# A change to a kernel

A Trainium2 kernel in raw Bass. Each change is traced through the code before it is run; then its result is given, and at the end why.

## The inputs

From the reference program:

~~~python
kernel_name = 'mk_adj_resnorm_d1_adj_r2_e5d22d'
_drawn_inputs = setup_inputs
def setup_inputs(seed: int=0):
    np.random.seed(seed)
    _w = jnp.asarray
    def _rec_inputs():
        import jax
        import jax.numpy as jnp
        _gk = jax.random.key(seed)
        x = 0.0002141 + 1 * jax.random.normal(jax.random.fold_in(_gk, 1), (128, 64, 384), jnp.float32)
        _a = jax.random.bernoulli(jax.random.fold_in(_gk, 2), 0.125, (128, 64, 64))
        _a = jnp.logical_or(_a, jnp.swapaxes(_a, -1, -2))
        _a = jnp.logical_or(_a, jnp.eye(64, dtype=bool))
        adj = _a.astype(jnp.int32)
        return (x, adj)
    x, adj = _rec_inputs()
    def _L0_gnn_setup():
        import jax, jax.numpy as jnp
        import numpy as np
        B, S, HID, DEP, DS, NTYPES = (8, 128, 384, 64, 384, 45)
        NEG = -1000000000.0
        key = jax.random.key(seed)
        ks = jax.random.split(key, 10)
        sc = lambda fan_in: 1.0 / np.sqrt(fan_in)
        return {'h': jax.random.normal(ks[0], (B, S, HID), dtype=jnp.float32), 'dep_type_matrix': jax.random.randint(ks[1], (B, S, S), 0, NTYPES), 'dep_emb_table': jax.random.normal(ks[2], (NTYPES, DEP), dtype=jnp.float32), 'W1_w': jax.random.normal(ks[3], (HID + DEP, DS), dtype=jnp.float32) * sc(HID + DEP), 'W1_b': jnp.zeros((DS,), dtype=jnp.float32), 'W2_w': jax.random.normal(ks[4], (HID + DEP, DS), dtype=jnp.float32) * sc(HID + DEP), 'W2_b': jnp.zeros((DS,), dtype=jnp.float32), 'gcn_w': jax.random.normal(ks[5], (HID, HID), dtype=jnp.float32) * sc(HID), 'gcn_b': jnp.zeros((HID,), dtype=jnp.float32), 'Wo_w': jax.random.normal(ks[6], (DS, HID), dtype=jnp.float32) * sc(DS), 'Wo_b': jnp.zeros((HID,), dtype=jnp.float32)}
    _L0_gnn_all = _L0_gnn_setup()
    _L0_gnn_in = {k: v for k, v in _L0_gnn_all.items() if k in ('dep_emb_table', 'W1_w', 'W1_b', 'W2_w', 'W2_b', 'gcn_w', 'gcn_b', 'Wo_w', 'Wo_b')}
    del _L0_gnn_all
    return {'x': x, 'adj': adj, 'L0_gnn_dep_emb_table': _L0_gnn_in['dep_emb_table'], 'L0_gnn_W1_w': _L0_gnn_in['W1_w'], 'L0_gnn_W1_b': _L0_gnn_in['W1_b'], 'L0_gnn_W2_w': _L0_gnn_in['W2_w'], 'L0_gnn_W2_b': _L0_gnn_in['W2_b'], 'L0_gnn_gcn_w': _L0_gnn_in['gcn_w'], 'L0_gnn_gcn_b': _L0_gnn_in['gcn_b'], 'L0_gnn_Wo_w': _L0_gnn_in['Wo_w'], 'L0_gnn_Wo_b': _L0_gnn_in['Wo_b']}
def setup_inputs(seed=0):
    import zlib
    import numpy as np
    out = dict(_drawn_inputs(seed))
    spreads = {'L0_gnn_W1_b': (0.0, 0.1),
     'L0_gnn_W2_b': (0.0, 0.1),
     'L0_gnn_gcn_b': (0.0, 0.1),
     'L0_gnn_Wo_b': (0.0, 0.1)}
    factors = {}
    for name, (base, spread) in spreads.items():
        noise = np.random.default_rng([zlib.crc32(name.encode()), seed]).standard_normal(out[name].shape)
        drawn = base * np.exp(spread * noise) if base else spread * noise
        out[name] = jnp.asarray(drawn.astype(out[name].dtype))
    for name, factor in factors.items():
        out[name] = (out[name] * factor).astype(out[name].dtype)
    return out
~~~

## The kernel

This version passes the check below. Parts that the changes do not touch are left out, as marked.

~~~python
from contextlib import ExitStack
import concourse.bass as bass
from concourse import mybir
F32 = mybir.dt.float32
F32R = mybir.dt.float32r
I32 = mybir.dt.int32
ALU = mybir.AluOpType
ACT = mybir.ActivationFunctionType
AX_X = mybir.AxisListType.X
AX_XY = mybir.AxisListType.XY
P = 128
NEG = 1.0e9
EPS = 1e-5
WARM_UP = 3
def gnn_layernorm_kernel(nc, x, x_t, adj, adj_t, edge, biases, w1_t, w2_t, gcn_w, wo_w, wo_b, out):
    HID, TOKENS = x_t.shape
    NODES = adj.shape[2]
    EDIM, NTYPES = edge.shape[0], edge.shape[1] - 2 * HID
    C = HID // P
    PAIRS = 4
    GT = PAIRS * P
    GROUPS = TOKENS // GT
    HALVES = PAIRS // 2
    HW = HID + 2
    MIX = PAIRS * NODES
    LAST = GROUPS - 1
# ... lines 27 to 36 left out
    with ExitStack() as ctx:
        def sb(name, shape, dt=F32):
            return ctx.enter_context(nc.sbuf_tensor(name, shape, dt))
        def sem(name):
            return ctx.enter_context(nc.semaphore(name))
        ident = sb("ident", [P, P])
# ... lines 43 to 48 left out
        b1_sb, b2_sb, gb_sb = (bias_sb[:, n * C:(n + 1) * C] for n in range(3))
# ... lines 50 to 61 left out
        wo_hi = sb("wo_hi", [P, C, HID], F32R)
# ... lines 63 to 70 left out
        hg_sb = sb("hg_sb", [P, 2, PAIRS, HID + 1])
        srow = sb("srow", [P, PAIRS])
        rel = sb("rel", [P, PAIRS, NODES])
        nmax = sb("nmax", [P, PAIRS])
        prob = sb("prob", [P, PAIRS, NODES])
        psum_row = sb("psum_row", [P, PAIRS])
        rsum = sb("rsum", [P, PAIRS])
        attn = sb("attn", [P, C, P])
        weights = sb("weights", [P, PAIRS, NODES])
        at_sb = sb("at_sb", [P, MIX])
        hs_sb = sb("hs_sb", [P, C, GT])
        hs_hi = sb("hs_hi", [P, C, GT], F32R)
        hs_lo = sb("hs_lo", [P, C, GT], F32R)
        y_sb = sb("y_sb", [P, 2, PAIRS, HID])
        stats = sb("stats", [P, PAIRS, 6])
        mv = sb("mv", [P, 3 * PAIRS, 2])
        veps = sb("veps", [P, 3 * PAIRS])
        mhalf = sb("mhalf", [P, 3 * PAIRS])
        eps_sb = sb("eps_sb", [P, 3 * PAIRS])
        rstd = sb("rstd", [P, 3 * PAIRS])
# ... lines 91 to 96 left out
        ones = sb("ones", [P, 1])
# ... lines 98 to 109 left out
        banks = ctx.enter_context(nc.psum_tensor("banks", [P, 8, 512], F32))
        bank = [banks[:, i, :] for i in range(8)]
        PROJ_BANK = [bank[4], bank[2], bank[3]]
        MIX_BANK = ((6, 6, 4), (7, 7, 5))
        VALUE_BANK = bank[1:5]
        score = bank[0]
        M_BANK = bank[5:8]
        PROJ0_BANK = bank[5:8]
        C_BANK = bank[3], bank[4]
        edge_loaded = [sem(f"edge_loaded{i}") for i in range(2)]
        emb_ready = sem("emb_ready")
        bias_loaded = sem("bias_loaded")
        w12_loaded = [sem(f"w12_loaded{c}") for c in range(C)]
        gcn_loaded = sem("gcn_loaded")
        wob_loaded = sem("wob_loaded")
        wo_loaded = sem("wo_loaded")
        xt0_loaded = sem("xt0_loaded")
        xt_loaded = [sem(f"xt_loaded{i}") for i in range(2)]
        x_loaded = [sem(f"x_loaded{i}") for i in range(2)]
# ... lines 129 to 132 left out
        rowmax_ready = sem("rowmax_ready")
        rowmax_mm = sem("rowmax_mm")
        allmax_ready = sem("allmax_ready")
        general_ready = sem("general_ready")
        ident_zero = sem("ident_zero")
        ident_ready = sem("ident_ready")
        warm_zero = sem("warm_zero")
        ones_ready = sem("ones_ready")
        c_mm = sem("c_mm")
        c12_sb_ready = sem("c12_sb_ready")
        c2_ready = sem("c2_ready")
        c1_ready = sem("c1_ready")
        xt0_hi = sem("xt0_hi")
        xt0_lo = sem("xt0_lo")
        m_mm = sem("m_mm")
        m_hi_ready = sem("m_hi_ready")
        m_lo_ready = sem("m_lo_ready")
        rk_mm = sem("rk_mm")
        rk_ready = sem("rk_ready")
# ... lines 152 to 163 left out
        hg_ready = sem("hg_ready")
        srow_ready = sem("srow_ready")
        masked = sem("masked")
        expd = sem("expd")
        normed = sem("normed")
        turn_mm = sem("turn_mm")
        at_ready = sem("at_ready")
        mix_begun = sem("mix_begun")
        mix_mm = sem("mix_mm")
        hsr = sem("hsr")
        hshi = sem("hshi")
        hslo = sem("hslo")
        out_mm = sem("out_mm")
        added = sem("added")
        statd = sem("statd")
        aggrd = sem("aggrd")
        veps_ready = sem("veps_ready")
        rstd_ready = sem("rstd_ready")
        y_ready = sem("y_ready")
# ... lines 183 to 213 left out
        def is_general(eng):
            eng.wait_ge(general_ready, 1)
            return eng.value_load(general[0:1, 0:1], min_val=0, max_val=1) > 0
        def f32(ap):
            return ap.bitcast(F32)
        def out_bank(g, q):
            if static(g, LAST - 2) and HALVES <= q:
                return bank[q - 1]
            if static(g, LAST - 1):
                return bank[(3, 1, 2, 3)[q]]
            if static(g, LAST):
                return bank[q + 1]
            return bank[(5, 6, 7, 1)[q]]
        def column(g, q):
            return q + PAIRS * max(g - (LAST - 2), 0) if isinstance(g, int) else q
        def x_home(g, slot):
            if static(g, LAST):
                return xt_sb[:, 0].rearrange("p c t -> p (c t)").rearrange("p (q d) -> p q d", d=HID)
            return x_sb[:, slot]
        def hs_home(g):
            return (xt_hi[:, 0], xt_lo[:, 0]) if static(g, LAST - 1) else (hs_hi, hs_lo)
        def run(eng, body):
            body(0, 0)
            body(1, 1)
            with eng.Fori(0, (GROUPS - 4) // 2) as i:
                body(2 * i + 2, 0)
                body(2 * i + 3, 1)
            body(LAST - 1, 0)
            body(LAST, 1)
        def static(g, n):
            return isinstance(g, int) and g == n
        def before(g, n):
            return not isinstance(g, int) or g < n
        def half(g, slot):
            return g // 2 if isinstance(g, int) else (g - slot) // 2
        STORES = [HALVES * (GROUPS // 2), HALVES * (GROUPS // 2 - 1) + PAIRS]
        block = ctx.enter_context(nc.Block())
        @block.sync
        def _(sp):
            def load_adj(g, slot):
                for e in range(2):
                    sp.dma_start(adj_sb[e * NODES:(e + 1) * NODES, slot], adj_rows[g][e]).then_inc(adj_loaded[slot], 16)
# ... lines 256 to 258 left out
            for c in range(C):
                sp.dma_start(w2t_sb[:, c, 0:HID], w2_t[c * P:(c + 1) * P]).then_inc(w12_loaded[c], 16)
            sp.dma_start(xt_sb[:, 0, :, 0:GT // 2], xt_cols[0][:, :, 0:GT // 2]).then_inc(xt0_loaded, 16)
            sp.dma_start(gcn_sb[:], gcn_w.rearrange("(c p) n -> p c n", p=P)).then_inc(gcn_loaded, 16)
            sp.dma_start(xt_sb[:, 0, :, GT // 2:GT], xt_cols[0][:, :, GT // 2:GT]).then_inc(xt_loaded[0], 16)
            load_adj(0, 0)
            sp.dma_start(xt_sb[:, 1], xt_cols[1]).then_inc(xt_loaded[1], 16)
            sp.dma_start(wob_sb[:], wo_b.to_broadcast([P, HID])).then_inc(wob_loaded, 16)
            sp.dma_start(wo_sb[:], wo_w.rearrange("(c p) n -> p c n", p=P)).then_inc(wo_loaded, 16)
            load_adj(1, 1)
            sp.dma_start(x_sb[:, 0], x_rows[0]).then_inc(x_loaded[0], 16)
            def body(g, par):
                if before(g, GROUPS - 2):
                    sp.wait_ge(score_mm, g + 1)
                    sp.wait_ge(xlo, g + 1)
                    sp.dma_start(xt_sb[:, par], xt_cols[g + 2]).then_inc(xt_loaded[par], 16)
                    sp.wait_ge(masked, 3 * (g + 1))
                    sp.wait_ge(adjmax, g + 1)
                    load_adj(g + 2, par)
                if not static(g, 0):
                    if before(g, LAST - 1):
                        sp.wait_ge(added, PAIRS * g)
                        sp.dma_start(x_sb[:, 1 - par], x_rows[g + 1]).then_inc(x_loaded[1 - par], 16)
                    elif static(g, LAST - 1):
                        sp.wait_ge(score_mm, g + 1)
                        sp.wait_ge(xlo, g + 1)
                        sp.dma_start(x_home(LAST, 1), x_rows[LAST]).then_inc(x_loaded[1], 16)
                    for h in range(HALVES):
                        qs = slice(2 * h, 2 * h + 2)
                        if static(g, LAST - 1) and h == 1:
                            continue
                        if static(g, LAST):
                            if h == 0:
                                sp.wait_ge(y_end, 1)
                                sp.dma_start(out_rows[g - 2][:, 2:4], y_sb[:, par, 2:4]).then_inc(stored[par], 16)
                            sp.wait_ge(y_end, h + 2)
                        else:
                            sp.wait_ge(y_ready, HALVES * (g - 1) + h + 1)
                        sp.dma_start(out_rows[g - 1][:, qs], y_sb[:, 1 - par, qs]).then_inc(stored[1 - par], 16)
            sp.dma_start(x_sb[:, 1], x_rows[1]).then_inc(x_loaded[1], 16)
            run(sp, body)
            for q in range(PAIRS):
                if q < PAIRS - 1:
                    sp.wait_ge(y_end, q + 4)
                else:
                    sp.wait_ge(y_ready, HALVES * (LAST - 1))
                sp.dma_start(out_rows[GROUPS - 1][:, q], y_sb[:, 1, q]).then_inc(stored[1], 16)
            again = is_general(sp)
# ... lines 307 to 320 left out
        def _(pe):
            def three(acc, a_hi, a_lo, b_hi, b_lo, first, last):
                pe.matmul(acc, a_hi, b_hi, start=first, stop=False)
                pe.matmul(acc, a_hi, b_lo, start=False, stop=False)
                return pe.matmul(acc, a_lo, b_hi, start=False, stop=last)
            def proj(g, par, into=PROJ_BANK):
                if not static(g, 0):
                    pe.wait_ge(hg_ready, PAIRS * (g + 1))
                for f in range(C):
                    fs = slice(f * P, (f + 1) * P)
                    for c in range(C):
                        mm = three(into[f][:, 0:GT], m_hi[:, c, fs], m_lo[:, c, fs],
                                   xt_hi[:, par, c, :], xt_lo[:, par, c, :], c == 0, c == C - 1)
                    mm.then_inc(proj_mm, 1)
            def score_stage(g, par):
                pe.wait_ge(gt_ready, C * (g + 1))
                for n in range(PAIRS):
                    for c in range(C):
                        for e in range(2):
                            q, h = HALVES * e + n // 2, n % 2
                            ts = slice(q * P + h * NODES, q * P + (h + 1) * NODES)
                            mm = pe.matmul(score[e * NODES:(e + 1) * NODES, n * NODES:(n + 1) * NODES],
                                           gt_sb[:, c, ts], xt_sb[:, par, c, ts], start=(c == 0), stop=(c == C - 1))
                mm.then_inc(score_mm, 1)
            def value(g, par, q):
                if static(g, 0):
                    if q == 0:
                        pe.wait_ge(xt0_lo, 1)
                    elif q == 2:
                        pe.wait_ge(xlo, 1)
                elif q == 0:
                    pe.wait_ge(xlo, g + 1)
                    if static(g, 1):
                        pe.wait_ge(hg_ready, PAIRS)
                    elif not static(g, 2):
                        pe.wait_ge(added, PAIRS * (g - 2))
                elif q == 3 and not static(g, 1):
                    pe.wait_ge(hshi, C * (g - 1))
                ts = slice(q * P, (q + 1) * P)
                for c in range(C):
                    if static(g, 0) and q == 0:
                        pe.wait_ge(gcn_lo_ready, C + c + 1)
                    mm = three(VALUE_BANK[q][:, 0:HW], xt_hi[:, par, c, ts], xt_lo[:, par, c, ts],
                               gcn_hi[:, c, :], gcn_lo[:, c, :], c == 0, c == C - 1)
                mm.then_inc(value_mm, 1)
            def turned(q):
                at = q % HALVES * P + q // HALVES * NODES
                return slice(at, at + NODES)
            def turn(g):
                pe.wait_ge(normed, 2 * (g + 1))
                for v in range(HALVES):
                    mm = pe.transpose(score[:, v * P:(v + 1) * P],
                                      weights[:, 2 * v:2 * v + 2, :].rearrange("p h n -> p (h n)"), ident[:])
                mm.then_inc(turn_mm, 1)
            def mix(g, par):
                pe.wait_ge(at_ready, g + 1)
                pe.wait_ge(hg_ready, PAIRS * (g + 1))
                if not static(g, LAST):
                    pe.wait_ge(gt_ready, C * (g + 1) + 1)
# ... lines 380 to 382 left out
                def pass_of(*streams):
                    for q in range(PAIRS):
                        for f, h in streams:
                            at = MIX * (f % 2)
                            rows = slice(h * NODES, (h + 1) * NODES)
                            for e in range(2):
                                mm = pe.matmul(
                                    bank[MIX_BANK[h][f]][e * NODES:(e + 1) * NODES, at + q * NODES:at + (q + 1) * NODES],
                                    hg_sb[rows, par, q, f * P + e * NODES:f * P + (e + 1) * NODES],
                                    at_sb[rows, turned(q)], start=True, stop=True)
                    return mm
                pass_of((0, 1), (2, 0))
                pass_of((1, 1), (0, 0))
                pass_of((2, 1), (1, 0)).then_inc(mix_mm, 1)
            def out_high(g, q, c):
                ts = slice(q * P, (q + 1) * P)
                acc = out_bank(g, q)[:, 0:HID]
                pe.matmul(acc, hs_home(g)[0][:, c, ts], wo_hi[:, c, :], start=(c == 0), stop=False)
                pe.matmul(acc, hs_home(g)[0][:, c, ts], wo_lo[:, c, :], start=False, stop=False)
            def out_low(g, q, c):
                ts = slice(q * P, (q + 1) * P)
                mm = pe.matmul(out_bank(g, q)[:, 0:HID], hs_home(g)[1][:, c, ts], wo_hi[:, c, :],
                               start=False, stop=(c == C - 1))
                if c == C - 1:
                    mm.then_inc(out_mm, 1)
            def warm(n):
                for _ in range(n):
                    pe.matmul(VALUE_BANK[0][:, 0:HID], attn[:, 0, :], attn[:, 0:C, :].rearrange("p q n -> p (q n)"),
                              start=True, stop=True)
            pe.wait_ge(warm_zero, 1)
            warm(WARM_UP)
            for n in range(2):
                pe.wait_ge(edge_loaded[n], 16)
# ... lines 416 to 424 left out
                for d in range(C):
                    mm = pe.matmul(M_BANK[d][:, 0:HID + 1], w1t_sb[:, c, d * P:(d + 1) * P], w2t_sb[:, c, :],
                                   start=(c == 0), stop=(c == C - 1))
                    if c == C - 1:
                        mm.then_inc(m_mm, 1)
            def r_stage(d):
                for c in range(C):
                    pe.matmul(score[:, d:d + 1], w2t_sb[:, c, d * P:(d + 1) * P], c1_sb[:, c:c + 1],
                              start=(c == 0), stop=(c == C - 1))
            pe.wait_ge(c1_ready, 1)
            r_stage(0)
            value(0, 0, 0)
            r_stage(1)
            value(0, 0, 1)
            r_stage(2)
            pe.wait_ge(ones_ready, 1)
            pe.wait_ge(c12_sb_ready, 1)
            pe.matmul(score[:, C:2 * C], ones[:].to_broadcast([P, P]), c12_sb[:],
                      start=True, stop=True).then_inc(rk_mm, 1)
            pe.wait_ge(m_lo_ready, C)
            pe.wait_ge(xlo, 1)
# ... lines 446 to 448 left out
            def out(g, qs):
                for q in qs:
                    if q == 0:
                        pe.wait_ge(hslo, C * (g + 1))
                    if static(g, LAST - 2) and q == 2:
                        pe.wait_ge(hg_ready, PAIRS * LAST + 1)
                    elif static(g, LAST - 1) and 0 < q:
                        pe.wait_ge(added, PAIRS * (g - 1) + q + 2)
                    elif q == PAIRS - 1 and before(g, LAST - 2):
                        pe.wait_ge(hg_ready, PAIRS * (g + 2) + 1)
                    for c in range(C):
                        out_high(g, q, c)
                        out_low(g, q, c)
            def out_last(g):
                for c in range(C):
                    pe.wait_ge(hshi, C * g + c + 1)
                    for q in range(2):
                        if c == 0:
                            pe.wait_ge(added, PAIRS * (g - 1) + q + 2)
                        out_high(g, q, c)
                    pe.wait_ge(hslo, C * g + c + 1)
                    for q in range(2):
                        out_low(g, q, c)
                pe.wait_ge(added, PAIRS * g)
                for q in range(2, PAIRS):
                    for c in range(C):
                        out_high(g, q, c)
                        out_low(g, q, c)
            def body(g, par):
                if not static(g, 0):
                    mix(g - 1, 1 - par)
                score_stage(g, par)
                if static(g, LAST):
                    out(g - 2, (2, 3))
                    out(g - 1, (0, 1))
                    turn(g)
                    out(g - 1, (2,))
                    mix(g, par)
                    out(g - 1, (3,))
                    return
                for q in range(PAIRS):
                    value(g + 1, 1 - par, q)
                if static(g, 0):
                    pe.wait_ge(ident_ready, 1)
                else:
                    if static(g, 1):
                        pe.wait_ge(wo_lo_ready, 1)
                    out(g - 1, range(2 if static(g, LAST - 1) else PAIRS))
                turn(g)
                proj(g + 1, 1 - par)
# ... lines 499 to 501 left out
            pe.wait_ge(at_ready, GROUPS)
            pe.transpose(score[0:1, 0:P], row_max[:], ident[:]).then_inc(rowmax_mm, 1)
            with pe.If(is_general(pe)):
                for slot in range(2):
# ... lines 506 to 523 left out
                with pe.Fori(0, TOKENS // P) as n:
# ... lines 525 to 540 left out
                    pe.wait_ge(pair_pick, 6 * n + 3)
                    pe.matmul(score[:, 0:P], pick_r[:], ident[:], start=False, stop=True).then_inc(pair_score_mm, 1)
                    pe.wait_ge(pair_attn, n + 1)
                    pe.transpose(score[:, P:2 * P], attn[:, 0, :], ident[:]).then_inc(pair_turn_mm, 1)
                    pe.wait_ge(pair_at_ready, n + 1)
                    for f in range(C):
# ... lines 547 to 555 left out
        def _(act):
# ... lines 557 to 561 left out
            def split_x(g, slot):
                act.wait_ge(xt_loaded[slot], 16 * (half(g, slot) + 1))
                act.copy(xt_hi[:, slot], xt_sb[:, slot]).then_inc(xhi, 1)
            def project_out(g, chunks=range(C)):
                for f in chunks:
                    act.wait_ge(proj_mm, C * g + f + 1)
                    act.activation(gt_sb[:, f, :], PROJ_BANK[f][:, 0:GT], ACT.Identity,
                                   bias=r_sb[:, f:f + 1]).then_inc(gt_ready, 1)
            def project0_out():
                for f in range(C):
                    act.wait_ge(proj_mm, f + 1)
                    act.activation(gt_sb[:, f, :], PROJ0_BANK[f][:, 0:GT], ACT.Identity,
                                   bias=r_sb[:, f:f + 1]).then_inc(gt_ready, 1)
            def row_terms(g, slot):
                act.wait_ge(hg_ready, PAIRS * (g + 1))
                for e in range(2):
                    for h in range(2):
                        at, of = slice(e * NODES, (e + 1) * NODES), slice(h * NODES, (h + 1) * NODES)
                        a = act.activation(srow[at, h:PAIRS:2], hg_sb[of, slot, HALVES * e:HALVES * (e + 1), HID], ACT.Identity,
                                           bias=k_sb[of, 0:1])
                a.then_inc(srow_ready, 1)
            def normalise_last(g, slot, n, pairs):
                act.wait_ge(nmr_ready, n)
                for q in pairs:
                    at = column(g, q)
                    a = act.activation(y_sb[:, slot, q, :], y_sb[:, slot, q, :], ACT.Identity,
                                       bias=nmr[:, at:at + 1], scale=rstd[:, at:at + 1])
                a.then_inc(y_end, 1)
            act.wait_ge(xt0_loaded, 16)
            act.copy(xt_hi[:, 0, :, 0:GT // 2], xt_sb[:, 0, :, 0:GT // 2]).then_inc(xt0_hi, 1)
            act.wait_ge(gcn_loaded, 16)
            for c in range(C):
                act.copy(gcn_hi[:, c, 0:HID], gcn_sb[:, c, :]).then_inc(gcn_hi_ready, 1)
            for d in range(C):
                act.wait_ge(m_mm, d + 1)
                act.copy(gcn_hi[:, d, HID:HW],
                         M_BANK[d][:, HID:HID + 1].to_broadcast([P, 2])).then_inc(gcn_hi_ready, 1)
            act.wait_ge(xt_loaded[0], 16)
            act.copy(xt_hi[:, 0, :, GT // 2:GT], xt_sb[:, 0, :, GT // 2:GT]).then_inc(xhi, 1)
            for d in range(C):
                act.wait_ge(gcn_lo_ready, C + d + 1)
                act.copy(m_hi[:, d, :], M_BANK[d][:, 0:HID]).then_inc(m_hi_ready, 1)
            split_x(1, 1)
            act.wait_ge(wo_loaded, 16)
            act.copy(wo_hi[:], wo_sb[:]).then_inc(wo_hi_ready, 1)
            act.wait_ge(rk_ready, 2)
            act.wait_ge(bias_loaded, 16)
            project0_out()
            row_terms(0, 0)
            def mixed(f):
                at, b0, b1 = MIX * (f % 2), MIX_BANK[0][f], MIX_BANK[1][f]
                halves = banks[:, b0:b1 + 1, at:at + MIX]
                return halves.rearrange("p h (q n) -> p h q n", n=NODES)
            def by_graph(row):
                return row.rearrange("p (q h n) -> p h q n", h=2, n=NODES)
            def weigh(g):
                act.wait_ge(masked, 3 * (g + 1))
                for q in range(PAIRS):
                    a = act.activation(prob[:, q, :], rel[:, q, :], ACT.Exp, bias=nmax[:, q:q + 1],
                                       accum_out=psum_row[:, q:q + 1])
                a.then_inc(expd, 1)
            def hidden(g):
                act.wait_ge(mix_mm, g + 1)
                for f in range(C):
                    act.activation(by_graph(hs_sb[:, f, :]), mixed(f), ACT.Relu,
                                   bias=gb_sb[:, f:f + 1]).then_inc(hsr, 1)
                    act.activation(by_graph(hs_home(g)[0][:, f, :]), mixed(f), ACT.Relu,
                                   bias=gb_sb[:, f:f + 1]).then_inc(hshi, 1)
            def body(g, par):
                if not static(g, 0):
                    hidden(g - 1)
                weigh(g)
                if before(g, LAST - 1):
                    split_x(g + 2, par)
                if before(g, LAST):
                    row_terms(g + 1, 1 - par)
                act.wait_ge(turn_mm, g + 1)
                act.copy(at_sb[:], score[:, 0:MIX]).then_inc(at_ready, 1)
                if before(g, LAST):
                    project_out(g + 1)
                else:
                    hidden(g)
# ... lines 644 to 656 left out
                    act.wait_ge(pair_mix_mm, n + 1)
                    for f in range(C):
                        a = act.activation(hs_sb[:, f, 0:P], bank[5][:, f * P:(f + 1) * P], ACT.Relu,
                                           bias=gb_sb[:, f:f + 1])
                    a.then_inc(pair_hs_ready, 1)
        @block.vector
        def _(dve):
            def value_out(g, slot, q):
                dve.wait_ge(value_mm, PAIRS * g + q + 1)
                dve.tensor_copy(hg_sb[:, slot, q, :], VALUE_BANK[q][:, 0:HID + 1]).then_inc(hg_ready, 1)
            def add_x(g, slot, q):
                if q == 0:
                    dve.wait_ge(xb, g + 1)
                    dve.wait_ge(stored[slot], 1 + 16 * HALVES * half(g, slot))
                dve.wait_ge(out_mm, PAIRS * g + q + 1)
                dve.tensor_tensor(y_sb[:, slot, q, :], out_bank(g, q)[:, 0:HID], x_home(g, slot)[:, q, :],
                                  ALU.add).then_inc(added, 1)
            def statistics(g, slot, q):
                dve.wait_ge(added, PAIRS * g + q + 1)
                dve.bn_stats(stats[:, q, :], y_sb[:, slot, q, :]).then_inc(statd, 1)
            def residual(g, slot, q):
                add_x(g, slot, q)
                statistics(g, slot, q)
            def moments(g, pairs):
                for q in pairs:
                    a = dve.bn_aggr(mv[:, column(g, q), :], stats[:, q, :])
                a.then_inc(aggrd, 1)
            def normalise(g, slot, n, pairs):
                dve.wait_ge(rstd_ready, HALVES * g + n)
                for q in pairs:
                    at = column(g, q)
                    a = dve.tensor_scalar(y_sb[:, slot, q, :], y_sb[:, slot, q, :], mv[:, at, 0:1], rstd[:, at:at + 1],
                                          ALU.subtract, ALU.mult)
                a.then_inc(y_ready, 1)
            dve.memset(attn[:], 0.0).then_inc(warm_zero, 1)
            dve.memset(ones[:], 1.0).then_inc(ones_ready, 1)
            dve.memset(adj_max[:], 0).then_inc(max_zero, 1)
            dve.wait_ge(edge_loaded[0], 16)
            dve.tensor_copy(emb2_sb, emb1_sb).then_inc(emb_ready, 1)
            dve.wait_ge(bias_loaded, 16)
            dve.wait_ge(c_mm, 1)
            dve.tensor_tensor(w2t_sb[:, :, HID], C_BANK[1][:, 0:C], b2_sb, ALU.add).then_inc(c2_ready, 1)
            dve.tensor_tensor(c2_sb[:], C_BANK[1][:, 0:C], b2_sb, ALU.add).then_inc(c2_ready, 1)
            dve.tensor_tensor(c1_sb[:], C_BANK[0][:, 0:C], b1_sb, ALU.add).then_inc(c1_ready, 1)
            dve.wait_ge(c2_ready, 2)
            dve.wait_ge(c1_ready, 1)
            dve.tensor_tensor(c12_sb[:], c1_sb[:], c2_sb[:], ALU.mult).then_inc(c12_sb_ready, 1)
            halves = [slice(0, GT // 2), slice(GT // 2, GT)]
            dve.wait_ge(xt0_hi, 1)
            dve.tensor_tensor(xt_lo[:, 0, :, halves[0]], xt_sb[:, 0, :, halves[0]], f32(xt_hi[:, 0, :, halves[0]]),
                              ALU.subtract).then_inc(xt0_lo, 1)
            for c in range(C):
                dve.wait_ge(gcn_hi_ready, c + 1)
                dve.tensor_tensor(gcn_lo[:, c, 0:HID], gcn_sb[:, c, :], f32(gcn_hi[:, c, 0:HID]),
                                  ALU.subtract).then_inc(gcn_lo_ready, 1)
            for d in range(C):
                dve.wait_ge(gcn_hi_ready, C + d + 1)
                dve.tensor_tensor(gcn_lo[:, d, HID:HW], M_BANK[d][:, HID:HID + 1].to_broadcast([P, 2]),
                                  f32(gcn_hi[:, d, HID:HW]), ALU.subtract).then_inc(gcn_lo_ready, 1)
            dve.wait_ge(xhi, 1)
            dve.tensor_tensor(xt_lo[:, 0, :, halves[1]], xt_sb[:, 0, :, halves[1]], f32(xt_hi[:, 0, :, halves[1]]),
                              ALU.subtract).then_inc(xlo, 1)
            for d in range(C):
                dve.wait_ge(m_hi_ready, d + 1)
                dve.tensor_tensor(m_lo[:, d, :], M_BANK[d][:, 0:HID], f32(m_hi[:, d, :]),
                                  ALU.subtract).then_inc(m_lo_ready, 1)
            value_out(0, 0, 0)
            value_out(0, 0, 1)
            dve.wait_ge(rk_mm, 1)
            dve.tensor_copy(r_sb[:], score[:, 0:C]).then_inc(rk_ready, 1)
            dve.tensor_reduce(k_sb[:], score[:, C:2 * C], AX_X, ALU.add).then_inc(rk_ready, 1)
            dve.wait_ge(wo_hi_ready, 1)
            dve.tensor_tensor(wo_lo[:], wo_sb[:], f32(wo_hi[:]), ALU.subtract).then_inc(wo_lo_ready, 1)
            for q in range(2, PAIRS):
                value_out(0, 0, q)
            def most(slot):
                dve.tensor_tensor(adj_max[:], adj_max[:], adj_sb[:, slot], ALU.max).then_inc(adjmax, 1)
            def low_half(g, chunks):
                for f in chunks:
                    dve.wait_ge(hsr, C * g + f + 1)
                    dve.wait_ge(hshi, C * g + f + 1)
                    dve.tensor_tensor(hs_home(g)[1][:, f, :], hs_sb[:, f, :], f32(hs_home(g)[0][:, f, :]),
                                      ALU.subtract).then_inc(hslo, 1)
            def body(g, par):
                dve.wait_ge(score_mm, g + 1)
                dve.wait_ge(negm, g + 1)
                dve.wait_ge(srow_ready, g + 1)
                for q in range(PAIRS):
                    a = dve.scalar_tensor_tensor(rel[:, q, :], score[:, q * NODES:(q + 1) * NODES],
                                                 srow[:, q:q + 1], adj_sb[:, par, q, :], ALU.add, ALU.mult)
                a.then_inc(masked, 1)
                dve.wait_ge(masked, 3 * g + 1)
                dve.tensor_tensor(rel[:], rel[:], neg_sb[:, par], ALU.add).then_inc(masked, 1)
                dve.wait_ge(masked, 3 * g + 2)
                dve.tensor_reduce(nmax[:], rel[:], AX_X, ALU.max, negate=True).then_inc(masked, 1)
                if static(g, LAST):
                    add_x(g - 2, par, 2)
                    low_half(g - 1, range(C))
                elif static(g, 0):
                    value_out(1, 1, 0)
                    value_out(1, 1, 1)
                else:
                    value_out(g + 1, 1 - par, 0)
                    low_half(g - 1, range(C))
                    value_out(g + 1, 1 - par, 1)
                dve.wait_ge(expd, g + 1)
                dve.reciprocal(rsum[:], psum_row[:]).then_inc(normed, 1)
                dve.wait_ge(normed, 2 * g + 1)
                dve.tensor_tensor(weights[:], prob[:], rsum[:].rearrange("p (q o) -> p q o", o=1)
                                  .to_broadcast([P, PAIRS, NODES]), ALU.mult).then_inc(normed, 1)
                if static(g, LAST):
                    statistics(g - 2, par, 2)
                    residual(g - 2, par, 3)
# ... lines 770 to 778 left out
                    dve.wait_ge(adjmax, GROUPS)
                    dve.tensor_reduce(row_max[:], adj_max[:], AX_XY, ALU.max).then_inc(rowmax_ready, 1)
                    low_half(g, (0,))
                    add_x(g - 1, 1 - par, 3)
# ... lines 783 to 814 left out
            dve.wait_ge(rowmax_mm, 1)
            dve.tensor_reduce(all_max[:], score[0:1, 0:P], AX_X, ALU.max).then_inc(allmax_ready, 1)
            dve.wait_ge(allmax_ready, 1)
            dve.tensor_scalar(general[:], all_max[:], 1.0, None, ALU.is_gt).then_inc(general_ready, 1)
            normalise(LAST, 1, PAIRS, (PAIRS - 1,))
            with dve.If(is_general(dve)):
# ... lines 821 to 828 left out
                dve.wait_ge(c_all_ready, 1)
                dve.tensor_tensor(c12_all[:], c1_all[:], c2_all[:], ALU.mult).then_inc(c12_ready, 1)
                dve.wait_ge(tables_mm, 1)
                for c in range(C):
                    dve.tensor_copy(u_all[:, c, :], bank[3][:, c * NTYPES:(c + 1) * NTYPES])
                    dve.tensor_copy(r_all[:, c, :], bank[4][:, c * NTYPES:(c + 1) * NTYPES])
                dve.tensor_copy(k_all[:], bank[5][:, 0:NTYPES]).then_inc(tables_ready, 1)
                dve.wait_ge(tables_ready, 1)
                dve.wait_ge(zero_ready, 1)
                dve.wait_ge(kinds_ready, 1)
                def spread(row):
                    return row.rearrange("p (o t) -> p o t", o=1).to_broadcast([P, NODES, NTYPES])
                with dve.Fori(0, TOKENS // P) as n:
# ... lines 842 to 845 left out
                    dve.tensor_copy(xr_sb[:], bank[4][:, 0:NTYPES])
                    dve.tensor_tensor(xu_sb[:], bank[3][:, 0:NTYPES], k_all[:], ALU.add).then_inc(pair_x_ready, 1)
                    dve.wait_ge(pair_adj_loaded, 32 * (n + 1))
                    for side, row in ((1, xr_sb), (0, xu_sb)):
# ... lines 850 to 856 left out
                        dve.wait_ge(pair_pick, done + 1)
                        dve.tensor_tensor(onehot[:], onehot[:], spread(row[:]), ALU.mult).then_inc(pair_pick, 1)
                        dve.wait_ge(pair_pick, done + 2)
                        if side:
# ... lines 861 to 871 left out
                    a.then_inc(pair_rel, 1)
                    dve.tensor_scalar(edges[:], adj_sb[:, 0, 0, :], 0, None, ALU.not_equal).then_inc(pair_rel, 1)
                    dve.wait_ge(pair_rel, 5 * n + 2)
                    dve.tensor_scalar(neg_sb[:, 0, 0, :], edges[:], NEG, -NEG, ALU.mult, ALU.add)
                    dve.tensor_tensor(rel[:, 0, :], rel[:, 0, :], edges[:], ALU.mult).then_inc(pair_rel, 1)
                    dve.wait_ge(pair_rel, 5 * n + 3)
                    dve.tensor_tensor(rel[:, 0, :], rel[:, 0, :], neg_sb[:, 0, 0, :], ALU.add).then_inc(pair_rel, 1)
                    dve.wait_ge(pair_rel, 5 * n + 4)
                    dve.tensor_reduce(nmax[:, 0:1], rel[:, 0, :], AX_X, ALU.max, negate=True).then_inc(pair_rel, 1)
                    dve.wait_ge(pair_exp, n + 1)
                    dve.reciprocal(rsum[:, 0:1], psum_row[:, 0:1]).then_inc(pair_rsum, 1)
# ... lines 883 to 890 left out
                    dve.tensor_tensor(y_sb[:, 0, 0, :], bank[6][:, 0:HID], x_sb[:, 0, 0, :],
                                      ALU.add).then_inc(pair_y, 1)
                    dve.wait_ge(pair_y, 3 * n + 1)
                    dve.tensor_tensor(y_sb[:, 0, 0, :], y_sb[:, 0, 0, :], wob_sb[:], ALU.add).then_inc(pair_y, 1)
                    dve.wait_ge(pair_y, 3 * n + 2)
                    dve.bn_stats(stats[:, 0, :], y_sb[:, 0, 0, :]).then_inc(pair_y, 1)
# ... lines 897 to 900 left out
                    dve.tensor_scalar(y_sb[:, 0, 0, :], y_sb[:, 0, 0, :], mv[:, 0, 0:1], rstd[:, 0:1],
                                      ALU.subtract, ALU.mult).then_inc(pair_y_ready, 1)
        @block.gpsimd
        def _(pool):
            def split_x(g, slot):
                pool.wait_ge(xhi, g + 1)
                pool.tensor_tensor(xt_lo[:, slot], xt_sb[:, slot], f32(xt_hi[:, slot]),
                                   ALU.subtract).then_inc(xlo, 1)
            def mask(g, slot):
                pool.tensor_scalar(neg_sb[:, slot], adj_sb[:, slot], NEG, -NEG, ALU.mult, ALU.add).then_inc(negm, 1)
            def bias_x(g, slot):
                pool.wait_ge(x_loaded[slot], 16 * (half(g, slot) + 1))
                pool.tensor_tensor(x_home(g, slot), x_home(g, slot),
                                   wob_sb[:].rearrange("p (o n) -> p o n", o=1).to_broadcast([P, PAIRS, HID]),
                                   ALU.add).then_inc(xb, 1)
            def inverse_std(g, part, qs):
                n = HALVES * g + part + 1
                qs = slice(column(g, qs.start), column(g, qs.start) + qs.stop - qs.start)
                pool.wait_ge(aggrd, n)
                pool.tensor_tensor(veps[:, qs], mv[:, qs, 1], eps_sb[:, qs], ALU.add).then_inc(veps_ready, 1)
                pool.wait_ge(veps_ready, n)
                pool.tensor_tensor(rstd[:, qs], veps[:, qs], mhalf[:, qs], ALU.pow).then_inc(rstd_ready, 1)
            def shift(g, part, pairs):
                pool.wait_ge(rstd_ready, HALVES * g + part + 1)
                for q in pairs:
                    at = column(g, q)
                    a = pool.tensor_scalar(nmr[:, at:at + 1], mv[:, at, 0:1], rstd[:, at:at + 1], -1.0, ALU.mult, ALU.mult)
                a.then_inc(nmr_ready, 1)
            pool.memset(mhalf[:], -0.5)
            pool.memset(eps_sb[:], EPS)
            pool.iota(kinds[:], pattern=[[1, NTYPES]], base=0, channel_multiplier=0).then_inc(kinds_ready, 1)
            pool.memset(ident[:], 0.0).then_inc(ident_zero, 1)
            pool.wait_ge(ident_zero, 1)
            pool.affine_select(out=ident[:], in_=ident[:], compare_op=ALU.not_equal, fill=1.0, base=0,
                               pattern=[[-1, P]], channel_multiplier=1).then_inc(ident_ready, 1)
            pool.wait_ge(adj_loaded[0], 32)
            mask(0, 0)
# ... lines 938 to 940 left out
            def body(g, par):
                if static(g, LAST):
                    inverse_std(g - 2, 1, slice(2, 4))
                    shift(g - 2, 1, (2, 3))
                    for h in range(HALVES):
                        inverse_std(g - 1, h, slice(2 * h, 2 * h + 2))
                        shift(g - 1, h, (2 * h, 2 * h + 1))
                    return
                pool.wait_ge(normed, 2 * (g + 1))
                pool.wait_ge(adj_loaded[1 - par], 32 * (half(g + 1, 1 - par) + 1))
                bias_x(g, par)
                mask(g + 1, 1 - par)
                if before(g, LAST - 1):
                    split_x(g + 2, par)
                else:
                    bias_x(LAST, 1)
                if not static(g, 0):
                    inverse_std(g - 1, 0, slice(0, 2))
                    if before(g, LAST - 1):
                        inverse_std(g - 1, 1, slice(2, 4))
# ... lines 961 to 965 left out
            with pool.If(is_general(pool)):
                with pool.Fori(0, TOKENS // P) as n:
                    pool.wait_ge(pair_aggr, n + 1)
                    pool.tensor_tensor(veps[:, 0:1], mv[:, 0, 1:2], eps_sb[:, 0:1], ALU.add).then_inc(pair_veps, 1)
                    pool.wait_ge(pair_veps, n + 1)
                    pool.tensor_tensor(rstd[:, 0:1], veps[:, 0:1], mhalf[:, 0:1], ALU.pow).then_inc(pair_rstd, 1)
def kernel(x, adj, L0_gnn_dep_emb_table, L0_gnn_W1_w, L0_gnn_W1_b, L0_gnn_W2_w, L0_gnn_W2_b,
# ... lines 973 to 979 left out
    def columns(b):
        return np.asarray(b).reshape(-1, P).T
# ... lines 982 to 996 left out
    for name, a in laid_out.items():
        a = np.ascontiguousarray(a)
        arrays[f"in_{name}_dram"] = a
        args.append(nc.dram_tensor(f"in_{name}_dram", a.shape, mybir.dt.from_np(a.dtype), kind="ExternalInput").ap())
    out = nc.dram_tensor("out_0_dram", x.shape, F32, kind="ExternalOutput").ap()
# ... lines 1002 to 1005 left out
~~~

## The check

Each version is built for the chip and then run in the instruction-level simulator with its race detector on. The run must end, and the outputs must be finite and agree with the reference within bounds. A version can fail by a data race, a semaphore race, a deadlock, NaN or inf, wrong values, a read of memory that it has not written, or a refusal by the build. The simulator fills memory that was never written with NaN and refuses most reads of bytes that still belong to an earlier tile. The race detector takes semaphore waits and drains, with what follows from them, as order. Queue order serves between TensorE's matmuls and transposes, except in the row-tile case below; on another engine it does not order a compute instruction's write after an earlier compute instruction's read, whatever the distance. It also counts as data races, when nothing orders them, two engines on one PSUM bank and 32-partition quadrant, reads included; two matmuls from different row tiles of one tiling mode into one bank and quadrant; and two Pool instructions in which different Q7 cores both read or both write the same 16 partitions, the cores being counted from each operand's start partition. A wait on an engine's compute instruction covers its earlier compute instructions. Most reads of SBUF or PSUM bytes last written under another tensor's name are refused, padding included.

## Change 1, to the kernel above

~~~diff
--- before.py
+++ after.py
@@ -78,7 +78,9 @@
         attn = sb("attn", [P, C, P])
         weights = sb("weights", [P, PAIRS, NODES])
         at_sb = sb("at_sb", [P, MIX])
-        hs_sb = sb("hs_sb", [P, C, GT])
+        gb_diag = sb("gb_diag", [P, HID])
+        gb_row = sb("gb_row", [P, HID + 1])
+        hs_sb = sb("hs_sb", [P, C, P])
         hs_hi = sb("hs_hi", [P, C, GT], F32R)
         hs_lo = sb("hs_lo", [P, C, GT], F32R)
         y_sb = sb("y_sb", [P, 2, PAIRS, HID])
@@ -116,6 +118,8 @@
         M_BANK = bank[5:8]
         PROJ0_BANK = bank[5:8]
         C_BANK = bank[3], bank[4]
+        GB_BANK = bank[4]
+        BLOCKS = 0, 2, 1
         edge_loaded = [sem(f"edge_loaded{i}") for i in range(2)]
         emb_ready = sem("emb_ready")
         bias_loaded = sem("bias_loaded")
@@ -139,6 +143,9 @@
         warm_zero = sem("warm_zero")
         ones_ready = sem("ones_ready")
         c_mm = sem("c_mm")
+        gb_diag_ready = sem("gb_diag_ready")
+        gb_mm = sem("gb_mm")
+        gb_row_ready = sem("gb_row_ready")
         c12_sb_ready = sem("c12_sb_ready")
         c2_ready = sem("c2_ready")
         c1_ready = sem("c1_ready")
@@ -170,7 +177,6 @@
         at_ready = sem("at_ready")
         mix_begun = sem("mix_begun")
         mix_mm = sem("mix_mm")
-        hsr = sem("hsr")
         hshi = sem("hshi")
         hslo = sem("hslo")
         out_mm = sem("out_mm")
@@ -232,6 +238,12 @@
             return x_sb[:, slot]
         def hs_home(g):
             return (xt_hi[:, 0], xt_lo[:, 0]) if static(g, LAST - 1) else (hs_hi, hs_lo)
+        def mixed(f):
+            at, b0, b1 = MIX * (f % 2), MIX_BANK[0][f], MIX_BANK[1][f]
+            halves = banks[:, b0:b1 + 1, at:at + MIX]
+            return halves.rearrange("p h (q n) -> p h q n", n=NODES)
+        def by_graph(row):
+            return row.rearrange("p (q h n) -> p h q n", h=2, n=NODES)
         def run(eng, body):
             body(0, 0)
             body(1, 1)
@@ -355,7 +367,7 @@
                     elif not static(g, 2):
                         pe.wait_ge(added, PAIRS * (g - 2))
                 elif q == 3 and not static(g, 1):
-                    pe.wait_ge(hshi, C * (g - 1))
+                    pe.wait_ge(hslo, C * (g - 1))
                 ts = slice(q * P, (q + 1) * P)
                 for c in range(C):
                     if static(g, 0) and q == 0:
@@ -397,13 +409,13 @@
             def out_high(g, q, c):
                 ts = slice(q * P, (q + 1) * P)
                 acc = out_bank(g, q)[:, 0:HID]
-                pe.matmul(acc, hs_home(g)[0][:, c, ts], wo_hi[:, c, :], start=(c == 0), stop=False)
+                pe.matmul(acc, hs_home(g)[0][:, c, ts], wo_hi[:, c, :], start=(c == BLOCKS[0]), stop=False)
                 pe.matmul(acc, hs_home(g)[0][:, c, ts], wo_lo[:, c, :], start=False, stop=False)
             def out_low(g, q, c):
                 ts = slice(q * P, (q + 1) * P)
                 mm = pe.matmul(out_bank(g, q)[:, 0:HID], hs_home(g)[1][:, c, ts], wo_hi[:, c, :],
-                               start=False, stop=(c == C - 1))
-                if c == C - 1:
+                               start=False, stop=(c == BLOCKS[-1]))
+                if c == BLOCKS[-1]:
                     mm.then_inc(out_mm, 1)
             def warm(n):
                 for _ in range(n):
@@ -431,6 +443,10 @@
                 for c in range(C):
                     pe.matmul(score[:, d:d + 1], w2t_sb[:, c, d * P:(d + 1) * P], c1_sb[:, c:c + 1],
                               start=(c == 0), stop=(c == C - 1))
+            pe.wait_ge(ones_ready, 1)
+            pe.wait_ge(gb_diag_ready, 1)
+            pe.matmul(GB_BANK[:, 0:HID], ones[:].to_broadcast([P, P]), gb_diag[:],
+                      start=True, stop=True).then_inc(gb_mm, 1)
             pe.wait_ge(c1_ready, 1)
             r_stage(0)
             value(0, 0, 0)
@@ -456,22 +472,22 @@
                         pe.wait_ge(added, PAIRS * (g - 1) + q + 2)
                     elif q == PAIRS - 1 and before(g, LAST - 2):
                         pe.wait_ge(hg_ready, PAIRS * (g + 2) + 1)
-                    for c in range(C):
+                    for c in BLOCKS:
                         out_high(g, q, c)
                         out_low(g, q, c)
             def out_last(g):
-                for c in range(C):
-                    pe.wait_ge(hshi, C * g + c + 1)
+                for n, c in enumerate(BLOCKS):
+                    pe.wait_ge(hshi, C * g + n + 1)
                     for q in range(2):
-                        if c == 0:
+                        if n == 0:
                             pe.wait_ge(added, PAIRS * (g - 1) + q + 2)
                         out_high(g, q, c)
-                    pe.wait_ge(hslo, C * g + c + 1)
+                    pe.wait_ge(hslo, C * g + n + 1)
                     for q in range(2):
                         out_low(g, q, c)
                 pe.wait_ge(added, PAIRS * g)
                 for q in range(2, PAIRS):
-                    for c in range(C):
+                    for c in BLOCKS:
                         out_high(g, q, c)
                         out_low(g, q, c)
             def body(g, par):
@@ -608,12 +624,6 @@
             act.wait_ge(bias_loaded, 16)
             project0_out()
             row_terms(0, 0)
-            def mixed(f):
-                at, b0, b1 = MIX * (f % 2), MIX_BANK[0][f], MIX_BANK[1][f]
-                halves = banks[:, b0:b1 + 1, at:at + MIX]
-                return halves.rearrange("p h (q n) -> p h q n", n=NODES)
-            def by_graph(row):
-                return row.rearrange("p (q h n) -> p h q n", h=2, n=NODES)
             def weigh(g):
                 act.wait_ge(masked, 3 * (g + 1))
                 for q in range(PAIRS):
@@ -622,11 +632,10 @@
                 a.then_inc(expd, 1)
             def hidden(g):
                 act.wait_ge(mix_mm, g + 1)
-                for f in range(C):
-                    act.activation(by_graph(hs_sb[:, f, :]), mixed(f), ACT.Relu,
-                                   bias=gb_sb[:, f:f + 1]).then_inc(hsr, 1)
-                    act.activation(by_graph(hs_home(g)[0][:, f, :]), mixed(f), ACT.Relu,
-                                   bias=gb_sb[:, f:f + 1]).then_inc(hshi, 1)
+                for n, f in enumerate(BLOCKS):
+                    if n == C - 1:
+                        act.wait_ge(hslo, C * g + 1)
+                    act.activation(by_graph(hs_home(g)[0][:, f, :]), mixed(f), ACT.Relu).then_inc(hshi, 1)
             def body(g, par):
                 if not static(g, 0):
                     hidden(g - 1)
@@ -663,7 +672,10 @@
         def _(dve):
             def value_out(g, slot, q):
                 dve.wait_ge(value_mm, PAIRS * g + q + 1)
-                dve.tensor_copy(hg_sb[:, slot, q, :], VALUE_BANK[q][:, 0:HID + 1]).then_inc(hg_ready, 1)
+                if static(g, 0) and q == 0:
+                    dve.wait_ge(gb_row_ready, 1)
+                dve.tensor_tensor(hg_sb[:, slot, q, :], VALUE_BANK[q][:, 0:HID + 1], gb_row[:],
+                                  ALU.add).then_inc(hg_ready, 1)
             def add_x(g, slot, q):
                 if q == 0:
                     dve.wait_ge(xb, g + 1)
@@ -698,6 +710,11 @@
             dve.tensor_tensor(w2t_sb[:, :, HID], C_BANK[1][:, 0:C], b2_sb, ALU.add).then_inc(c2_ready, 1)
             dve.tensor_tensor(c2_sb[:], C_BANK[1][:, 0:C], b2_sb, ALU.add).then_inc(c2_ready, 1)
             dve.tensor_tensor(c1_sb[:], C_BANK[0][:, 0:C], b1_sb, ALU.add).then_inc(c1_ready, 1)
+            dve.memset(gb_row[:, HID:HID + 1], 0.0)
+            dve.wait_ge(ident_ready, 1)
+            for c in range(C):
+                a = dve.tensor_scalar(gb_diag[:, c * P:(c + 1) * P], ident[:], gb_sb[:, c:c + 1], None, ALU.mult)
+            a.then_inc(gb_diag_ready, 1)
             dve.wait_ge(c2_ready, 2)
             dve.wait_ge(c1_ready, 1)
             dve.tensor_tensor(c12_sb[:], c1_sb[:], c2_sb[:], ALU.mult).then_inc(c12_sb_ready, 1)
@@ -713,6 +730,8 @@
                 dve.wait_ge(gcn_hi_ready, C + d + 1)
                 dve.tensor_tensor(gcn_lo[:, d, HID:HW], M_BANK[d][:, HID:HID + 1].to_broadcast([P, 2]),
                                   f32(gcn_hi[:, d, HID:HW]), ALU.subtract).then_inc(gcn_lo_ready, 1)
+            dve.wait_ge(gb_mm, 1)
+            dve.tensor_copy(gb_row[:, 0:HID], GB_BANK[:, 0:HID]).then_inc(gb_row_ready, 1)
             dve.wait_ge(xhi, 1)
             dve.tensor_tensor(xt_lo[:, 0, :, halves[1]], xt_sb[:, 0, :, halves[1]], f32(xt_hi[:, 0, :, halves[1]]),
                               ALU.subtract).then_inc(xlo, 1)
@@ -731,13 +750,18 @@
                 value_out(0, 0, q)
             def most(slot):
                 dve.tensor_tensor(adj_max[:], adj_max[:], adj_sb[:, slot], ALU.max).then_inc(adjmax, 1)
-            def low_half(g, chunks):
-                for f in chunks:
-                    dve.wait_ge(hsr, C * g + f + 1)
-                    dve.wait_ge(hshi, C * g + f + 1)
-                    dve.tensor_tensor(hs_home(g)[1][:, f, :], hs_sb[:, f, :], f32(hs_home(g)[0][:, f, :]),
-                                      ALU.subtract).then_inc(hslo, 1)
+            def low_half(g, parts):
+                for n in parts:
+                    f = BLOCKS[n]
+                    dve.wait_ge(hshi, C * g + n + 1)
+                    for h in range(HALVES):
+                        a = dve.scalar_tensor_tensor(by_graph(hs_home(g)[1][:, f, :])[:, h], mixed(f)[:, h], 0.0,
+                                                     by_graph(f32(hs_home(g)[0][:, f, :]))[:, h], ALU.max,
+                                                     ALU.subtract)
+                    a.then_inc(hslo, 1)
             def body(g, par):
+                if not static(g, 0):
+                    low_half(g - 1, range(C))
                 dve.wait_ge(score_mm, g + 1)
                 dve.wait_ge(negm, g + 1)
                 dve.wait_ge(srow_ready, g + 1)
@@ -751,13 +775,11 @@
                 dve.tensor_reduce(nmax[:], rel[:], AX_X, ALU.max, negate=True).then_inc(masked, 1)
                 if static(g, LAST):
                     add_x(g - 2, par, 2)
-                    low_half(g - 1, range(C))
                 elif static(g, 0):
                     value_out(1, 1, 0)
                     value_out(1, 1, 1)
                 else:
                     value_out(g + 1, 1 - par, 0)
-                    low_half(g - 1, range(C))
                     value_out(g + 1, 1 - par, 1)
                 dve.wait_ge(expd, g + 1)
                 dve.reciprocal(rsum[:], psum_row[:]).then_inc(normed, 1)
~~~

### Trace

1. The hunks in order.
 - SBUF: `gb_diag` [P,384] and `gb_row` [P,385] are new, and `hs_sb` shrinks from [P,C,512] to [P,C,128].
 - Names: `GB_BANK = bank[4]` and `BLOCKS = 0, 2, 1`.
 - Semaphores: `gb_diag_ready`, `gb_mm` and `gb_row_ready` are new, and `hsr` goes.
 - `mixed` and `by_graph` move to the outer scope.
 - `value` q==3 waits on `hslo` in place of `hshi`.
 - `out_high`, `out_low`, `out` and `out_last` walk `BLOCKS`.
 - PE gets one matmul of ones by `gb_diag` into bank 4.
 - `hidden` does one Relu per block without bias, and before the third it waits on `hslo`.
 - `value_out` adds `gb_row`.
 - DVE setup builds `gb_diag` and `gb_row`.
 - `low_half` reads PSUM itself and moves to the start of DVE's body.

2. Space. `hs_sb` gives back 6144 - 1536 = 4608 bytes per partition. The new tensors take 1536 + 1540 = 3076. The total falls. The printed uses of `hs_sb` are the pair path's `[:, f, 0:P]`, which fits.

3. Is the bias algebra right? Previously hs = relu(mix + b). Now hg = value + b, and mix = sum over n of a[n]·hg[n]. `weights` is `prob` times the reciprocal of `psum_row`, the accumulated sum of that same row, so each row sums to 1 up to rounding and mix gains exactly b. Column HID feeds `row_terms`; `dve.memset(gb_row[:, HID:HID + 1], 0.0)` leaves it unchanged. The general path keeps its own `bias=gb_sb`. Whether it rereads `hg_sb` is left out, but adj holds only 0 and 1, so `general` is 0 and that path does not run. Values agree.

4. Who writes `gb_row` before its first read? DVE multiplies `ident` by `gb_sb[:, c:c+1]` after `bias_loaded` 16 and `ident_ready` 1. Pool reaches `ident_ready` with no outside wait in the printed lines. The matmul sums 128 partitions of a diagonal, so every output row holds b[c*128+j] at column c*128+j: [P,P] by [P,384], within one bank. DVE waits `gb_mm` 1, copies 384 columns and increments `gb_row_ready`. `value_out(0,0,0)` waits for it, and that wait covers the earlier memset of column 384. All 385 columns are written.

5. Is bank 4 free for that matmul? `C_BANK[1]` is bank 4, and DVE's two reads of it precede the instructions ending in `gb_diag_ready`; PE's wait covers them. `M_BANK` is 5 to 7, so the ACT and DVE reads there do not touch bank 4. The next writer is `value(0,0,3)`. The printed `pe.wait_ge(xlo, 1)` comes before the left-out lines holding the later values, and `value` itself waits `xlo` at q==2. The increment to 1 is on the DVE subtract placed after the `gb_row` copy, so the copy has finished. Closed.

6. Can setup lock? PE needs `gb_diag_ready`, which needs only `c_mm`, `bias_loaded`, `edge_loaded` and `ident_ready`. The m stage, with `m_mm`, is already issued before that wait, so ACT can make `gcn_hi`. DVE then passes the `gcn_lo` loops and reaches `gb_mm`, which PE issues before `c1_ready` and before any value. No cycle.

7. ACT against DVE on the mix banks. `MIX_BANK` gives f=0 banks 6,7 columns 0:256; f=1 banks 6,7 columns 256:512; f=2 banks 4,5. The Trainium skill's PSUM page counts two engines in one bank and quadrant as a collision even when both read and columns differ, so f=0 and f=1 must not overlap. For g=0:
 - ACT reads f=0 (6,7), hshi=1.
 - ACT reads f=2 (4,5), while DVE, after hshi 1, reads 6,7.
 - ACT waits hslo 1, which is on DVE's h=1 instruction and covers h=0, then reads f=1 in 6,7.
 - DVE waits hshi 2, so ACT has left 4,5, and reads them.
 - DVE waits hshi 3, then reads 6,7.
 Each pairing is on different banks. For a middle g=10 the thresholds are hslo 31 and hshi 31, 32, 33: the same pattern.

8. Does PE overwrite a mix bank while DVE still reads it? Body g issues `mix(g-1)`, then values of g+1 in banks 1, 2, 3, with bank 4 for q=3 behind hslo `C*g`: all three blocks of g-1. In body 1, `value(2)` waits hslo 3, as needed; in body 0, `value(1)` follows no mix. `out(g-1)` into 5, 6, 7 waits hslo `C*g` at q==0. The next mix comes after that wait on the same queue. In body LAST, `out(LAST-1,(0,1))` waits hslo `C*LAST` before `mix(LAST)`; `out(LAST-2,(2,3))` goes into banks 1 and 2.

9. The tail. `out_bank(LAST, 3)` is bank 4, holding half of f=2. `out_last` waits hslo `C*g+1..3` for its first two rows, banks 1 and 2, before q=2,3. Bank 4 is read out by then. Its call sits in left-out lines; the function itself carries the waits.

10. Does moving `low_half` to the start of DVE's body make a cycle? It needs `hidden(g-1)`, which needs `mix_mm` g. Mix needs `at_ready`, `hg_ready` 4g and `gt_ready`, all from body g-1. Score of g already followed mix on PE, so DVE waited for mix before too. ACT runs `hidden(g-1)` first in its body, and its hslo wait is met by DVE's first block there. In LAST, `low_half(g, (0,))` is printed before `add_x(g-1, 1-par, 3)`, releasing ACT's third block. Three lines of `mix` and the later blocks' calls are left out; the diff does not touch them.

11. What ordering left with `hsr` and the old place? `hs_hi` and `hs_lo` are rewritten after `mix_mm`, which follows `out(g-2)` on PE; DVE inherits this through hshi. Slot `1-par` of `hg_sb` is rewritten after `value_mm`, issued behind `mix(g-1)`, its reader. For LAST-1 the homes are `xt_hi[:,0]` and `xt_lo[:,0]`, whose values and projection ended earlier on PE's queue. The earlier waits are only stronger.

12. Operands. `scalar_tensor_tensor` takes one PSUM input, [P,4,64] from `mixed(f)[:, h]`, an immediate 0.0, and an SBUF input and output of [P,4,64]; max then subtract gives relu(mix) - hi. `value_out` likewise has one PSUM input. Relu without bias reads the same value. Accumulation starts at c=0 and stops, with `out_mm`, at c=1, the last of `BLOCKS`. That fits.

13. Weighing up: no fault was found. The riskiest new access is DVE's read of banks 6,7 in `low_half` beside ACT's; `act.wait_ge(hslo, C * g + 1)` with the 0, 2, 1 order closes it, and the hslo wait in `value` guards bank 4. Left-out lines keep a small doubt. The forecast is a pass.

Verdict before the run: it passes the check (chance of passing: 86 in 100).

### Result

The version passed the check. It also gave the right result on a Trainium2 chip.

## Why change 1 passed

A near version failed with a data race:

~~~text
PsumBankConflict: PSUM bank conflict (core 0): DVE READ(banks) and the earlier PE WRITE(banks) both use PSUM bank 2, partitions 0-31, and nothing orders them: the earlier instruction is PE instruction #36 and engine DVE is only synchronized with PE instructions through #19.
Prior Instruction I-323 :  PE Matmult out=[dt.float32@banks_set+1024:[[4096, 128], [1, 386]]] in=[dt.float32r@gcn_lo_set:[[1158, 128], [1, 386]], dt.float32r@xt_hi_set+128:[[3072, 128], [1, 128]]] start_tensor_calc=False stop_tensor_calc=False tile_size=(128, 128) tile_position=(0, 0) 
[cut]
~~~

From that version to this one:

~~~diff
--- before.py
+++ after.py
@@ -119,5 +119,5 @@
         PROJ0_BANK = bank[5:8]
         C_BANK = bank[3], bank[4]
-        GB_BANK = bank[2]
+        GB_BANK = bank[4]
         BLOCKS = 0, 2, 1
         edge_loaded = [sem(f"edge_loaded{i}") for i in range(2)]
@@ -731,4 +731,6 @@
                 dve.tensor_tensor(gcn_lo[:, d, HID:HW], M_BANK[d][:, HID:HID + 1].to_broadcast([P, 2]),
                                   f32(gcn_hi[:, d, HID:HW]), ALU.subtract).then_inc(gcn_lo_ready, 1)
+            dve.wait_ge(gb_mm, 1)
+            dve.tensor_copy(gb_row[:, 0:HID], GB_BANK[:, 0:HID]).then_inc(gb_row_ready, 1)
             dve.wait_ge(xhi, 1)
             dve.tensor_tensor(xt_lo[:, 0, :, halves[1]], xt_sb[:, 0, :, halves[1]], f32(xt_hi[:, 0, :, halves[1]]),
@@ -738,6 +740,4 @@
                 dve.tensor_tensor(m_lo[:, d, :], M_BANK[d][:, 0:HID], f32(m_hi[:, d, :]),
                                   ALU.subtract).then_inc(m_lo_ready, 1)
-            dve.wait_ge(gb_mm, 1)
-            dve.tensor_copy(gb_row[:, 0:HID], GB_BANK[:, 0:HID]).then_inc(gb_row_ready, 1)
             value_out(0, 0, 0)
             value_out(0, 0, 1)
~~~

The easiest place to break was DVE's one-off read of `GB_BANK` in setup. That bank is soon a `VALUE_BANK`, and two engines on one PSUM bank and quadrant need an order between them; that rule is in the check and on the skill's PSUM page.

With `GB_BANK = bank[2]`, the message shows a DVE read against a PE write at `banks_set+1024`, which is bank 2, with `xt_hi_set+128`: `value(0, 0, 1)`. That call has no wait for the copy. `value(0, 0, 0)` before it waits only up to `gcn_lo_ready` 6, and the copy stood even after the `m_lo` loop. The message says DVE is synchronized through PE #19, likely the gb matmul.

Now the bank is 4, written next by `value(0, 0, 3)`. The copy sits before the DVE instructions that raise `xlo` and `m_lo_ready`. PE passes `pe.wait_ge(m_lo_ready, C)` and `pe.wait_ge(xlo, 1)` first, and a wait on an engine's compute instruction covers its earlier compute instructions. Both moves count: bank 4 with the late copy would have neither wait covering it, and bank 2 with the early copy would still meet `value(0, 0, 1)` unordered (both not run).

In the loop, `BLOCKS = 0, 2, 1` with `act.wait_ge(hslo, C * g + 1)` keeps ACT and DVE on different mix banks.

The trace in hindsight. The forecast was right. Step 5 decided it: bank 4's next writer lies behind `xlo`. It leaves out `m_lo_ready`, a second printed wait that covers the copy. Step 7 rightly closed the mix banks.

Step 10 has one false detail: "`at_ready`, `hg_ready` 4g and `gt_ready`, all from body g-1". At g=1, `hg_ready` 4 comes from setup's four `value_out(0, 0, q)`; in general count 4g completes group g-1, whose first two `value_out` calls stand in body g-2. The conclusion survives.

Steps 3, 5, 9 and 10 leaned on left-out lines: the general path, the calls of the later values, the `out_last` call, the later `low_half` calls. The pass settles the last three for this run; the general path does not run on this input.

To carry over. To carry over, as a rule: when a setup step borrows a PSUM bank that a later matmul reuses, check that the increment of the copy out of it, or of a later compute instruction or drain on the copy's engine, is one that the matmul's engine waits for, directly or through another engine's wait, before that reuse; both the choice of bank and the place of the copy decide this.
